# A change to a kernel

A Trainium2 kernel in raw Bass. Each change is traced through the code before it is run; then its result is given, and at the end why.

## The kernel

This version passes the check below. Parts that the changes do not touch are left out, as marked.

~~~python
from collections import namedtuple
from contextlib import ExitStack
import numpy as np
import concourse.bass as bass
from concourse import mybir
F32 = mybir.dt.float32
F32R = mybir.dt.float32r
FP8 = mybir.dt.float8e4
U32 = mybir.dt.uint32
ALU = mybir.AluOpType
ACT = mybir.ActivationFunctionType
AX_X = mybir.AxisListType.X
P = 128
QBLK = 32
FP6_MAX = 7.5
FP6_TO_FP8 = 64.0
SCALE_FLOOR = 1e-30
LN_EPS = 1e-5
LOWEST = -3.0e38
def build(nc, io):
    B, S, D = io.x.shape
    KEYS = io.mask_t.shape[0]
    E = io.wg.shape[1]
    TOP = P
    C = D // P
    GRP = 4
    GT = GRP * P
    N = B * S // P
    G = N // GRP
    GB = G // B
    NB = D // QBLK
    SEG = G * E
    ROWS = B * E
    CB = B * KEYS
    assert D == 512 and KEYS == P and SEG == P and C == GRP and S % GT == 0
    ctx = ExitStack()
    sem_names = """
        c_ident c_misc c_ctx c_vbias c_late c_wq c_wk c_wv c_wf c_wc1 c_wc2
        a_set d_set g_set p_set d_chain g_chain
        p_av p_t1 p_t2 p_t3 p_t4 p_q p_f p_c p_s p_l
        d_x1 d_st1 d_st2 d_st3 d_st4 d_lo1 d_lo2 d_lo3 d_lo4 d_x2 d_x3 d_xs d_q8 d_amax d_s d_shi
        a_xn1 a_xc a_xn3 a_xn4 a_hi1 a_hi2 a_hi3 a_hi4 a_q a_s a_l
        g_r1 g_r2 g_r3 g_r4 g_x1b g_xd g_qlo g_x2b g_slo
        k_top k_cand k_sum k_exp k_tr k_out k_pos a_soft
        a_w d_w g_w p_tok a_thi d_tlo a_h d_hhi g_hlo p_h p_y d_y
    """.split()
    sm = namedtuple("Semaphores", sem_names)(*[ctx.enter_context(nc.semaphore(n)) for n in sem_names])
    XR = 10
    RAW = 3
    WR = 5
    sem_x = [ctx.enter_context(nc.semaphore(f"x_in{i}")) for i in range(XR)]
    sem_mask = [ctx.enter_context(nc.semaphore(f"mask_in{i}")) for i in range(2)]
    sem_seg = [ctx.enter_context(nc.semaphore(f"logits_out{i}")) for i in range(2)]
    sem_bn = [ctx.enter_context(nc.semaphore(f"sums{i}")) for i in range(4)]
    sem_x3 = [ctx.enter_context(nc.semaphore(f"x3_out{i}")) for i in range(2)]
    sem_xn4 = [ctx.enter_context(nc.semaphore(f"xn4_out{i}")) for i in range(2)]
    sem_raw = [ctx.enter_context(nc.semaphore(f"raw_in{i}")) for i in range(RAW)]
    sem_tok = [[ctx.enter_context(nc.semaphore(f"tok_in{i}{b}")) for b in range(B)] for i in range(2)]
    sem_add = [ctx.enter_context(nc.semaphore(f"added{b}")) for b in range(B)]
    top = [-(-nc.sbuf_base // 64) * 64]
    def place(name, shape, dt=F32, at=None):
        size = int(np.prod(shape[1:])) * mybir.dt.size(dt)
        off = top[0] if at is None else at
        if at is None:
            top[0] = off + -(-size // 32) * 32
        return nc.alloc_sbuf_tensor_at(name, shape, dt, offset=off)
    ident = place("ident", [P, P])
    segbase = place("segbase", [P, 1])
    bq = place("bq", [P, C])
    bk = place("bk", [P, C])
    bg = place("bg", [E, 1])
    eps_exp = place("minus_half", [P, 1])
    fbias = place("ffn_bias", [P, D])
    cbias = place("mix_bias", [P, B, D])
    at_seg = top[0]
    seg = place("seg_logits", [P, GT])
    b1 = place("b1", [P, E])
    b2 = place("b2", [P, E])
    b3 = place("b3", [P, E])
    slots = [12, 4, 4, 4]
# ... lines 81 to 127 left out
    KB = 1024
# ... lines 129 to 157 left out
    es = place("es", [ROWS, GB])
    w_raw = [place(f"w_raw{i}", [P, C, D]) for i in range(RAW)]
    w_h = [place(f"w_h{i}", [P, C, D], F32R) for i in range(WR)]
    w_l = [place(f"w_l{i}", [P, C, D], F32R) for i in range(WR)]
    tok = [place(f"tok{i}", [P, B, D]) for i in range(2)]
    tok_h, tok_l = place("tokT_h", [P, C, B * P], F32R), place("tokT_l", [P, C, B * P], F32R)
    h32 = [place(f"h32_{i}", [P, 2 * B * P]) for i in range(2)]
    h_h = [place(f"hT_h{i}", [P, C, B * P], F32R) for i in range(2)]
    h_l = [place(f"hT_l{i}", [P, C, B * P], F32R) for i in range(2)]
    y = [[place(f"y{i}{b}", [P, D]) for b in range(B)] for i in range(2)]
    assert top[0] <= nc.sbuf_usable_end, (top[0], nc.sbuf_usable_end)
    def banks(*names):
        return [ctx.enter_context(nc.psum_tensor(n, [P, GT], F32)) for n in names]
    ps = banks(*[f"bank{i}" for i in range(8)])
    ps_ta, ps_tb, ps_q, ps_av, ps_f, ps_c, ps_s = ps[0], ps[1], ps[2:4], ps[4], ps[5], ps[6], ps[7]
    ps_wf = (ps_ta, ps_av, ps_f, ps_c)
    ps_tok, ps_hid, ps_y = ps[0:2], ps[2:6], ps[6:8]
    def chunked(w):
        return w.rearrange("(c p) n -> p c n", p=P)
    def rows_on_all(v, n):
        return v.rearrange("(a n) -> a n", a=1).to_broadcast([P, n])
    def link(eng, ins, sem, chain):
        chain[0] += 1
        ins.then_inc(sem, 1)
        eng.wait_ge(sem, chain[0])
    def three_passes(pe, out, pairs):
        last = None
        n = 0
        for a_h, a_l, b_h, b_l in pairs:
            for a, b in ((a_h, b_h), (a_h, b_l), (a_l, b_h)):
                last = pe.matmul(out, a, b, start=(n == 0), stop=(n == 3 * len(pairs) - 1))
                n += 1
        return last
    def four_transposes(pe, bank, src):
        for c in range(C):
            last = pe.transpose(bank[:, c * P:(c + 1) * P], src[:, c * P:(c + 1) * P], ident[:, :])
        return last
    def blocks(t):
        return t.rearrange("p (n k) -> p n k", k=QBLK)
    def spread(s, n):
        return s.unsqueeze(2).to_broadcast([P, n, QBLK])
    def in4(bank):
        return bank[:, :].rearrange("p (c t) -> p c t", c=C)
    def batch(k):
        return k // (N // B)
    def cols(j):
        return slice((j % GRP) * P, (j % GRP + 1) * P)
    LAST = N + 3
    def valid(j):
        return 0 <= j < N
    def q_of(n):
        return n // GRP, n % GRP, n
    def q_units(k):
        n = k + GRP + 1
        return q_of(n) if n < N else None
    def scores_of(k):
        g = (k + 1) // GRP
        return g if (k + 1) % GRP == 0 and 0 <= g < G else None
    def logits_of(k):
        g = (k - 6) // GRP
        return g if (k - 6) % GRP == 0 and 0 <= g < G else None
    def counts(order):
        at = {what: n + 1 for n, what in enumerate(order.split())}
        at["all"] = len(order.split())
        return at
    A = counts("wq ctx wk wv k k wc2 cm wf wf wf wf wc1")
    V = counts("wq ctx wk wg mean k k wf8 v v wf wf wf wf cm wc2 bias bias")
    T = counts("k k v v wf wf wf wf mix mix")
    GS = counts("half wv wf wc1")
    order = [(0, 0), (0, 1)]
    for e in range(1, E):
        order += [(e, 0), (e - 1, 2), (e, 1)]
    order += [(E - 1, 2)]
    when = {w: i for i, w in enumerate(order)}
    on_pool = [i < 4 or i % 3 == 2 for i in range(len(order))]
    lo_count = [sum(1 for n in range(i + 1) if on_pool[n] == on_pool[i]) for i in range(len(order))]
    AHEAD = 3
    def lo_done(eng, i):
        eng.wait_ge(sm.g_w if on_pool[i] else sm.d_w, lo_count[i])
    def phase1_over(eng):
        eng.wait_ge(sm.p_c, N)
        eng.wait_ge(sm.p_l, G)
        eng.wait_ge(sm.d_x3, N)
        eng.wait_ge(sm.a_l, G)
        for s in range(2):
            eng.wait_ge(sem_x3[s], 16 * (N // 2))
            eng.wait_ge(sem_xn4[s], 16 * (N // 2))
            eng.wait_ge(sem_seg[s], 16 * (G // 2))
    def setup_over(eng):
        eng.wait_ge(sm.a_set, A["all"])
        eng.wait_ge(sm.d_set, V["all"])
        eng.wait_ge(sm.p_set, T["all"])
    def w1_split(eng):
        eng.wait_ge(sm.g_set, GS["all"])
    def used(eng, i):
        e, layer = order[i]
        if layer == 2:
            eng.wait_ge(sm.p_y, B * (e + 1))
        else:
            eng.wait_ge(sm.p_h, 4 * e + 2 * layer + 2)
    block = ctx.enter_context(nc.Block())
    @block.sync
    def _(sp):
        def load_x(j):
            if j >= XR:
                sp.wait_ge(sm.d_x1, j - XR + 1)
            sp.dma_start(x_in[j % XR][:, :], x_tiles[j]).then_inc(sem_x[j % XR], 16)
        def load_mask(g):
            if g >= 2:
                sp.wait_ge(sm.d_s, g - 1)
            s = (g % GB) * GT
            sp.dma_start(mask[g % 2][:, :], io.mask_t[:, s:s + GT]).then_inc(sem_mask[g % 2], 16)
# ... lines 270 to 300 left out
        sp.dma_start(bg[:, :], io.bg).then_inc(sm.c_late, 16)
        sp.dma_start(segbase[:, :], io.segbase).then_inc(sm.c_late, 16)
        sp.dma_start(fbias[:, :], rows_on_all(io.bf, D)).then_inc(sm.c_late, 16)
        for b in range(B):
            sp.dma_start(cbias[:, b, :], rows_on_all(io.bc, D)).then_inc(sm.c_late, 16)
        for dst, src in ((b1, io.b1), (b2, io.b2), (b3, io.b3)):
            sp.dma_start(dst[:, :], rows_on_all(src, E)).then_inc(sm.c_late, 16)
        for k in range(0, LAST + 1):
            if k + XR < N:
                load_x(k + XR)
            g = k // GRP
            if k % GRP == 0 and 1 < g + 1 < G:
                load_mask(g + 1)
            j = k - 3
            if valid(j):
                sp.wait_ge(sm.d_x3, j + 1)
                sp.dma_start(out_tiles[j], x3[j % 2][:, :]).then_inc(sem_x3[j % 2], 16)
                sp.wait_ge(sm.a_xn4, j + 1)
                sp.dma_start(xn4_tiles[j], xn4[j % 2][:, :]).then_inc(sem_xn4[j % 2], 16)
            g = logits_of(k - 1)
            if g is not None:
                sp.wait_ge(sm.a_l, g + 1)
                first = g // GB * E * GB + g % GB
                sp.dma_start(seg[first:first + (E - 1) * GB + 1:GB, :], lt[:, :]).then_inc(sem_seg[g % 2], 16)
        def load_raw(i):
            e, layer = order[i]
            if i >= RAW:
                sp.wait_ge(sm.a_w, i - RAW + 1)
                lo_done(sp, i - RAW)
            sp.dma_start(w_raw[i % RAW][:, :, :], chunked(io.w[layer][e])).then_inc(sem_raw[i % RAW], 16)
        phase1_over(sp)
        for i in range(RAW):
            load_raw(i)
        sp.wait_ge(sm.k_top, 1)
        sp.wait_ge(sm.a_soft, 1)
        sp.dma_start(cand[:, :, :], pack[:, :]).then_inc(sm.k_cand, 16)
        for i in range(RAW, len(order)):
            load_raw(i)
    @block.tensor
    def _(pe):
        def keep_warm(n, w, bank):
            for _ in range(n):
                pe.matmul(bank[:, :], w[:, 0, 0:P], w[:, 0, :], start=True, stop=True)
        def t1(j):
            pe.wait_ge(sm.a_xn1, j + 1)
            if j == 0:
                pe.wait_ge(sm.c_ident, 16)
            if j >= 10:
                pe.wait_ge(sm.d_lo2, j - 9)
            elif j >= 1:
                pe.wait_ge(sm.d_lo1, j)
            four_transposes(pe, ps_tb, xn1).then_inc(sm.p_t1, 1)
        def t4(j):
            pe.wait_ge(sm.a_xn4, j + 1)
            pe.wait_ge(sm.d_lo3, min(j + 2, N))
            if j >= 1:
                pe.wait_ge(sm.d_lo4, j)
            four_transposes(pe, ps_ta, xn4[j % 2]).then_inc(sm.p_t4, 1)
        def t2(j):
            pe.wait_ge(sm.g_xd, j + 1)
            pe.wait_ge(sm.d_lo1, min(j + 10, N))
            if j >= 1:
                pe.wait_ge(sm.d_lo2, j)
            four_transposes(pe, ps_tb, xd).then_inc(sm.p_t2, 1)
        def t3(j):
            pe.wait_ge(sm.a_xn3, j + 1)
            if j >= 2:
                pe.wait_ge(sm.d_lo4, j - 1)
            elif j >= 1:
                pe.wait_ge(sm.d_lo3, j)
            four_transposes(pe, ps_ta, xn3).then_inc(sm.p_t3, 1)
        def q_chunk(g, c, n):
            if n == 0:
                pe.wait_ge(sm.a_set, A["wq"])
                pe.wait_ge(sm.d_set, V["wq"])
            pe.wait_ge(sm.d_lo1, GRP * (g + 1))
            if n >= 2:
                pe.wait_ge(sm.a_q, n - 1)
            xh, xl = xT1[g % 2]
            e = slice(c * P, (c + 1) * P)
            three_passes(pe, ps_q[n % 2][:, :], [(wq_h[:, d, e], wq_l[:, d, e], xh[:, d, :], xl[:, d, :])
                                                 for d in range(C)]).then_inc(sm.p_q, 1)
        def scores(g):
            b = g // GB
            pe.wait_ge(sm.g_qlo, GRP * (g + 1))
            if g == 0:
                pe.wait_ge(sm.d_set, V["v"])
            pe.wait_ge(sm.a_s, g)
            pe.wait_ge(sm.a_l, max(0, g - 1))
            keys = slice(b * KEYS, (b + 1) * KEYS)
            three_passes(pe, ps_s[:, :], [(k_h[:, c, keys], k_l[:, c, keys], q_h[:, c, :], q_l[:, c, :])
                                          for c in range(C)]).then_inc(sm.p_s, 1)
        def attend(j):
            g, b = j // GRP, batch(j)
            pe.wait_ge(sm.g_slo, g + 1)
            pe.wait_ge(sm.d_x1, j)
            three_passes(pe, ps_av[:, :], [(s_h[:, cols(j)], s_l[:, cols(j)], v_h[:, b, :], v_l[:, b, :])])\
                .then_inc(sm.p_av, 1)
        def ffn(j):
            pe.wait_ge(sm.d_lo2, j + 1)
            pe.wait_ge(sm.d_x2, j)
            three_passes(pe, ps_f[:, :], [(xd_h[:, d, :], xd_l[:, d, :], wf_h[:, d, :], wf_l[:, d, :])
                                          for d in range(C)]).then_inc(sm.p_f, 1)
        def mix(j):
            pe.wait_ge(sm.d_lo3, j + 1)
            pe.wait_ge(sm.d_x3, j)
            three_passes(pe, ps_c[:, :], [(x3_h[:, d, :], x3_l[:, d, :], wc_h[:, d, :], wc_l[:, d, :])
                                          for d in range(C)]).then_inc(sm.p_c, 1)
        def logits(g):
            pe.wait_ge(sm.d_lo4, GRP * (g + 1))
            pe.wait_ge(sm.a_s, min(g + 2, G))
            pe.wait_ge(sm.a_l, g)
            three_passes(pe, ps_s[0:E, :], [(wg_h[:, d, :], wg_l[:, d, :], x4_h[:, d, :], x4_l[:, d, :])
                                            for d in range(C)]).then_inc(sm.p_l, 1)
        def keys():
            pe.wait_ge(sm.a_set, A["wk"])
            pe.wait_ge(sm.d_set, V["wk"])
            for c in range(C):
                e = slice(c * P, (c + 1) * P)
                out = (ps_av, ps_f)[c // 2][:, (c % 2) * CB:(c % 2 + 1) * CB]
                last = three_passes(pe, out, [(tw_h[:, d, e], tw_l[:, d, e], ctx_h[:, d, :], ctx_l[:, d, :])
                                              for d in range(C)])
                if c % 2:
                    last.then_inc(sm.p_set, 1)
        def values():
            pe.wait_ge(sm.a_set, A["wv"])
            pe.wait_ge(sm.g_set, GS["wv"])
            for b in range(B):
                keys = slice(b * KEYS, (b + 1) * KEYS)
                three_passes(pe, (ps_c, ps_s)[b][:, :],
                             [(ctx_h[:, d, keys], ctx_l[:, d, keys], wv_h[:, d, :], wv_l[:, d, :])
                              for d in range(C)]).then_inc(sm.p_set, 1)
        def ffn_weights():
            pe.wait_ge(sm.g_set, GS["wf"])
            pe.wait_ge(sm.d_set, V["v"])
            for kc in range(C):
                for oc in range(C):
                    last = pe.transpose(ps_wf[kc][:, oc * P:(oc + 1) * P],
                                        stage[3][:, oc, kc * P:(kc + 1) * P], ident[:, :])
                last.then_inc(sm.p_set, 1)
        def mean_mix():
            pe.wait_ge(sm.a_set, A["wc2"])
            pe.wait_ge(sm.d_set, V["wc2"])
            for b in range(B):
                three_passes(pe, (ps_av, ps_f)[b][:, :],
                             [(cm_h[:, d * B + b, :], cm_l[:, d * B + b, :], tw_h[:, d, :], tw_l[:, d, :])
                              for d in range(C)]).then_inc(sm.p_set, 1)
# ... lines 448 to 468 left out
        for k in range(LAST + 1):
# ... lines 470 to 481 left out
            if valid(k - 3):
                if not q_units(k):
                    pe.wait_ge(sm.a_q, N)
                    keep_warm(4 if valid(k) else 9, wq_h, ps_q[0])
                t4(k - 3)
            if valid(k):
                t2(k)
            if valid(k + 1):
                attend(k + 1)
            if valid(k - 2):
                mix(k - 2)
            if logits_of(k) is not None:
                if not valid(k):
                    keep_warm(6, wq_h, ps_q[0])
                logits(logits_of(k))
        phase1_over(pe)
        pe.wait_ge(sm.k_sum, 1)
        pe.transpose(ps[1][:, 0:ROWS], top_i[:, :], ident[0:ROWS, 0:ROWS]).then_inc(sm.k_tr, 1)
        pe.wait_ge(sm.k_out, 1)
        pe.transpose(ps[0][:, 0:ROWS], top_v[:, :], ident[0:ROWS, 0:ROWS]).then_inc(sm.k_tr, 1)
        def tokens(e):
            for b in range(B):
                pe.wait_ge(sem_tok[e % 2][b], 16 * (e // 2 + 1))
                if e == 0:
                    pe.wait_ge(sm.k_pos, 2)
                else:
                    pe.wait_ge(sm.d_tlo, B * (e - 1) + b + 1)
                four_transposes(pe, ps_tok[b], tok[e % 2][:, b, :]).then_inc(sm.p_tok, 1)
        def weights(i):
            pe.wait_ge(sm.a_w, i + 1)
            lo_done(pe, i)
            return w_h[i % WR], w_l[i % WR]
        def hidden(e, layer):
            i = when[(e, layer)]
            wh, wl = weights(i)
            if layer == 0:
                pe.wait_ge(sm.d_tlo, B * (e + 1))
                xh, xl = tok_h, tok_l
            else:
                pe.wait_ge(sm.g_hlo, 4 * e + 2)
                xh, xl = h_h[0], h_l[0]
            for pair in range(2):
                n = 4 * e + 2 * layer + pair
                if n >= 4:
                    pe.wait_ge(sm.a_h, n - 3)
                for o in range(2):
                    c = 2 * pair + o
                    f = slice(c * P, (c + 1) * P)
                    last = three_passes(pe, ps_hid[n % 4][:, o * B * P:(o + 1) * B * P],
                                        [(wh[:, d, f], wl[:, d, f], xh[:, d, :], xl[:, d, :]) for d in range(C)])
                last.then_inc(sm.p_h, 1)
        def outputs(e):
            i = when[(e, 2)]
            wh, wl = weights(i)
            pe.wait_ge(sm.g_hlo, 4 * e + 4)
            for b in range(B):
                n = B * e + b
                if e >= 1:
                    pe.wait_ge(sm.d_y, n - 1)
                t = slice(b * P, (b + 1) * P)
                three_passes(pe, ps_y[b][:, :], [(h_h[1][:, d, t], h_l[1][:, d, t], wh[:, d, :], wl[:, d, :])
                                                 for d in range(C)]).then_inc(sm.p_y, 1)
        wh, _ = weights(0)
        pe.wait_ge(sm.k_pos, 2)
        keep_warm(7, wh, ps_y[0])
        tokens(0)
        keep_warm(8, wh, ps_y[0])
        for e in range(E):
            hidden(e, 0)
            if e == 0:
                keep_warm(8, wh, ps_y[0])
            if e + 1 < E:
                tokens(e + 1)
            if e >= 1:
                outputs(e - 1)
            hidden(e, 1)
        pe.wait_ge(sm.a_h, 4 * E - 3)
        keep_warm(12, wh, ps_hid[0])
        outputs(E - 1)
    @block.scalar
    def _(act):
        def norm(which, j, src, dst, sem, g_sem):
            act.wait_ge(g_sem, j + 1)
            r = rstd[which]
            n = j % slots[which]
            act.activation(dst[:, :], src[:, :], ACT.Identity, bias=r[:, n, 2:3], scale=r[:, n, 1:2])\
                .then_inc(sem, 1)
        def hi(sem, dst, src):
            act.activation(dst, src, ACT.Copy).then_inc(sem, 1)
        def setup(what):
            if what == "wq":
# ... lines 573 to 580 left out
            if what == "k":
                act.wait_ge(sm.c_misc, CONSTS)
                kt = s32[:, :].rearrange("p (a t) -> p a t", a=2)
                for c in range(C):
# ... lines 585 to 587 left out
                    ins = act.activation(kt[:, c % 2, :], (ps_av, ps_f)[c // 2][:, (c % 2) * CB:(c % 2 + 1) * CB],
                                         ACT.Relu, bias=bk[:, c:c + 1])
                    if c % 2:
                        ins.then_inc(sm.a_set, 1)
# ... lines 592 to 610 left out
        def norm1(j):
            act.wait_ge(sm.p_t1, j)
            norm(0, j, x_in[j % XR], xn1, sm.a_xn1, sm.g_r1)
        def hi1(j):
            act.wait_ge(sm.p_t1, j + 1)
            act.wait_ge(sm.p_q, max(0, GRP * (j // GRP - 1)))
            hi(sm.a_hi1, xT1[j // GRP % 2][0][:, :, cols(j)], in4(ps_tb))
        def q_relu(g, c, n):
            if n == 0:
                act.wait_ge(sm.c_misc, CONSTS)
            act.wait_ge(sm.p_q, n + 1)
            if n >= 2:
                act.wait_ge(sm.g_qlo, n - 1)
            act.activation(q32[n % 2][:, :], ps_q[n % 2][:, :], ACT.Relu, bias=bq[:, c:c + 1])
            act.wait_ge(sm.p_s, g)
            act.activation(q_h[:, c, :], ps_q[n % 2][:, :], ACT.Relu, bias=bq[:, c:c + 1]).then_inc(sm.a_q, 1)
        def s_relu(g):
            act.wait_ge(sm.p_s, g + 1)
            act.wait_ge(sm.g_slo, g)
            if g == 0:
                act.wait_ge(sm.d_set, V["v"])
            act.activation(s32[:, :], ps_s[:, :], ACT.Relu, scale=float(D) ** -0.5).then_inc(sm.a_s, 1)
        norm1(0)
        hi1(0)
# ... lines 635 to 667 left out
        for k in range(LAST + 1):
# ... lines 669 to 671 left out
            if valid(j):
                act.wait_ge(sm.d_st2, j + 1)
                act.wait_ge(sm.d_q8, j)
                act.activation(xc[:, :], x1[j % 2][:, :], ACT.Identity, bias=mv[1][:, j % 4, 0:1], scale=-1.0)\
                    .then_inc(sm.a_xc, 1)
            j = k - 2
# ... lines 678 to 682 left out
            if g is not None:
# ... lines 684 to 686 left out
                if g >= 1:
                    act.wait_ge(sem_seg[(g - 1) % 2], 16 * ((g - 1) // 2 + 1))
                act.activation(lt[:, :], ps_s[0:E, :], ACT.Identity, bias=bg[:, 0:1]).then_inc(sm.a_l, 1)
            j = k + 9
            if valid(j):
# ... lines 692 to 716 left out
                norm(2, j, x2[j % 2], xn3, sm.a_xn3, sm.g_r3)
            j = k + 10
            if valid(j):
                norm1(j)
        phase1_over(act)
        def split_hi(i):
            act.wait_ge(sem_raw[i % RAW], 16 * (i // RAW + 1))
            if i >= WR:
                used(act, i - WR)
            hi(sm.a_w, w_h[i % WR][:, :, :], w_raw[i % RAW][:, :, :])
        act.wait_ge(sm.k_exp, 1)
        act.activation(exps[:, :], seg[:, :], ACT.Exp, bias=negm[:, 0:1], accum_out=pack[:, 2 * TOP:2 * TOP + 1])\
            .then_inc(sm.a_soft, 1)
        for i in range(AHEAD):
            split_hi(i)
        act.wait_ge(sm.k_exp, 2)
        act.activation(eg[:, :], cand[:, :, 0], ACT.Exp, bias=gmax[:, 1:2]).then_inc(sm.a_soft, 1)
        act.wait_ge(sm.k_exp, 3)
        act.activation(ge[1][:, 0:TOP], top_v[:, :], ACT.Exp, bias=gmax[:, 1:2]).then_inc(sm.a_soft, 1)
        def token_hi(e):
            for b in range(B):
                act.wait_ge(sm.p_tok, B * e + b + 1)
                act.wait_ge(sm.p_h, max(0, 4 * (e - 1) + 2))
                hi(sm.a_thi, tok_h[:, :, b * P:(b + 1) * P], in4(ps_tok[b]))
        def relu(e, layer, pair):
            n = 4 * e + 2 * layer + pair
            act.wait_ge(sm.p_h, n + 1)
            if n >= 2:
                act.wait_ge(sm.g_hlo, n - 1)
            act.activation(h32[n % 2][:, :], ps_hid[n % 4][:, :], ACT.Relu, bias=(b1, b2)[layer][:, e:e + 1])\
                .then_inc(sm.a_h, 1)
        token_hi(0)
        nxt = AHEAD
        for e in range(E):
            if nxt < len(order):
                split_hi(nxt)
                nxt += 1
            relu(e, 0, 0)
            relu(e, 0, 1)
            if e + 1 < E:
                token_hi(e + 1)
            for _ in range(2):
                if nxt < len(order) and e > 0:
                    split_hi(nxt)
                    nxt += 1
            relu(e, 1, 0)
            relu(e, 1, 1)
        assert nxt == len(order)
    @block.vector
    def _(dve):
        chain = [0]
        def then(ins):
            link(dve, ins, sm.d_chain, chain)
        bn_count = [0] * 4
        def sums(which, j, src):
            dve.bn_stats(bn6[which][:, j % 2, :], src[:, :]).then_inc(sem_bn[which], 1)
            bn_count[which] += 1
        def mean_var(which, j, sem):
            dve.wait_ge(sem_bn[which], bn_count[which])
            dve.bn_aggr(mv[which][:, j % slots[which], :], bn6[which][:, j % 2, :]).then_inc(sem, 1)
        def stats(which, j, src, sem):
            sums(which, j, src)
            mean_var(which, j, sem)
        def lo(sem, dst, src, hi_part):
            dve.tensor_tensor(dst, src, hi_part, ALU.subtract).then_inc(sem, 1)
        def quantise_scales(am, r75, sc, rec):
            then(dve.tensor_scalar(sc, am, r75, SCALE_FLOOR, ALU.mult, ALU.max))
            then(dve.reciprocal(rec, sc))
        def setup(what):
            if what == "wg":
                dve.wait_ge(sm.c_misc, CONSTS)
                then(dve.tensor_copy(wg_h[:, :, :], wg_raw[:, :, :]))
                lo(sm.d_set, wg_l[:, :, :], wg_raw[:, :, :], wg_h[:, :, :])
            if what == "wq":
                dve.wait_ge(sm.a_set, A["wq"])
                lo(sm.d_set, wq_l[:, :, :], stage[0][:, :, :], wq_h[:, :, :])
            if what == "ctx":
                dve.wait_ge(sm.a_set, A["ctx"])
                lo(sm.d_set, ctx_l[:, :, :], ctx_raw[:, :, :], ctx_h[:, :, :])
            if what == "wk":
                dve.wait_ge(sm.a_set, A["wk"])
                lo(sm.d_set, tw_l[:, :, :], stage[1][:, :, :], tw_h[:, :, :])
            if what == "k":
                kt = s32[:, :].rearrange("p (a t) -> p a t", a=2)
                for h in range(2):
                    dve.wait_ge(sm.a_set, A["k"] - 1 + h)
                    then(dve.tensor_copy(k_h[:, 2 * h:2 * h + 2, :], kt))
                    lo(sm.d_set, k_l[:, 2 * h:2 * h + 2, :], kt, k_h[:, 2 * h:2 * h + 2, :])
            if what == "v":
                dve.wait_ge(sm.c_vbias, 16)
                for b in range(B):
# ... lines 808 to 811 left out
                    then(dve.tensor_copy(v_h[:, b, :], s32[:, :]))
                    lo(sm.d_set, v_l[:, b, :], s32[:, :], v_h[:, b, :])
            if what == "wf8":
                dve.wait_ge(sm.c_wf, 16)
# ... lines 816 to 824 left out
            if what == "wf":
                for kc in range(C):
                    dve.wait_ge(sm.a_set, A["wf"] - C + 1 + kc)
                    lo(sm.d_set, wf_l[:, kc, :], ps_wf[kc][:, :], wf_h[:, kc, :])
            if what == "mean":
                then(dve.tensor_reduce(cmean[:, :], ctx_raw[:, :, :].rearrange("p c (b t) -> p (c b) t", b=B),
                                       AX_X, ALU.add))
                dve.tensor_scalar(cmean[:, :], cmean[:, :], 1.0 / KEYS, None, ALU.mult).then_inc(sm.d_set, 1)
            if what == "cm":
                dve.wait_ge(sm.a_set, A["cm"])
                lo(sm.d_set, cm_l[:, :, :], cmean[:, :].unsqueeze(2).to_broadcast([P, C * B, P]), cm_h[:, :, :])
            if what == "wc2":
                dve.wait_ge(sm.a_set, A["wc2"])
                lo(sm.d_set, tw_l[:, :, :], stage[1][:, :, :], tw_h[:, :, :])
            if what == "bias":
                dve.wait_ge(sm.c_late, LATE)
                for b in range(B):
# ... lines 842 to 844 left out
        def stats1(j):
            dve.wait_ge(sem_x[j % XR], 16 * (j // XR + 1))
            stats(0, j, x_in[j % XR], sm.d_st1)
        def lo1(j):
            i = j // GRP % 2
            dve.wait_ge(sm.a_hi1, j + 1)
            lo(sm.d_lo1, xT1[i][1][:, :, cols(j)], in4(ps_tb), xT1[i][0][:, :, cols(j)])
        def s_mask(g):
            dve.wait_ge(sm.a_s, g + 1)
            dve.wait_ge(sem_mask[g % 2], 16 * (g // 2 + 1))
            dve.tensor_tensor(s32[:, :], s32[:, :], mask[g % 2][:, :], ALU.add).then_inc(sm.d_s, 1)
            dve.wait_ge(sm.d_s, g + 1)
            dve.wait_ge(sm.p_av, GRP * g)
            dve.tensor_copy(s_h[:, :], s32[:, :]).then_inc(sm.d_shi, 1)
# ... lines 859 to 888 left out
        stats1(9)
        setup("bias")
        setup_over(dve)
        for k in range(LAST + 1):
# ... lines 893 to 935 left out
            if valid(j):
                dve.wait_ge(sm.a_hi3, j + 1)
                lo(sm.d_lo3, x3_l[:, :, :], in4(ps_ta), x3_h[:, :, :])
            j = k + 9
            if valid(j):
# ... lines 941 to 955 left out
            if valid(k - 3):
                j = k - 3
                dve.wait_ge(sm.a_hi4, j + 1)
                lo(sm.d_lo4, x4_l[:, :, cols(j)], in4(ps_ta), x4_h[:, :, cols(j)])
            j = k + 10
            if valid(j):
                mean_var(0, j, sm.d_st1)
            if valid(k):
                dve.wait_ge(sm.a_hi2, k + 1)
                lo(sm.d_lo2, xd_l[:, :, :], in4(ps_tb), xd_h[:, :, :])
        phase1_over(dve)
        last = seg
        for r in range(TOP // 8):
            now = seg if r == 0 else left[r % 3]
            eight = pack[:, 8 * r:8 * r + 8]
            chain[0] += 1
# ... lines 972 to 977 left out
            if r + 1 < TOP // 8:
                then(dve.match_replace(left[(r + 1) % 3][:, :], eight, now[:, :], LOWEST))
            else:
                then(dve.max_index(pos[:, 8 * r:8 * r + 8], eight, now[:, :]))
            last = now
# ... lines 983 to 986 left out
        def put(ins):
            chain[0] += 1
            ins.then_inc(sm.d_chain, 1)
            return chain[0]
        def need(n):
            dve.wait_ge(sm.d_chain, n)
# ... lines 993 to 1000 left out
        while reach:
            def half(t, h, s=reach):
                return t[:, :].rearrange("p (n h s) -> p n h s", h=2, s=s)[:, :, h, :]
            def part(t, s=reach):
                return t[:, 0:TOP].rearrange("p (n s) -> p n s", s=s)
            a, b, c, d = lv[now], li[now], lv[1 - now], li[1 - now]
            stages.append(Stage(half(a, 0), half(a, 1), half(b, 0), half(b, 1),
                                half(c, 0), half(d, 0), half(c, 1), half(d, 1), part))
            now = 1 - now
            reach //= 2
# ... lines 1011 to 1013 left out
        values_done = ids_done = chain[0]
        for i in range(len(stages) + 1):
            v = stages[i] if i < len(stages) else None
            w = stages[i - 1] if i >= 1 else None
            if v:
                need(values_done)
# ... lines 1020 to 1026 left out
                values_done = put(dve.tensor_tensor(v.high_v, v.va, v.vb, ALU.max))
            if w:
                need(minus)
                times = put(dve.tensor_tensor(step, was_a, step, ALU.mult))
            if v and v.low_v is not None:
                values_done = put(dve.tensor_tensor(v.low_v, v.va, v.vb, ALU.min))
            if w:
                need(times)
                if w.low_i is not None:
                    put(dve.tensor_tensor(w.low_i, w.ia, step, ALU.subtract))
                ids_done = put(dve.tensor_tensor(w.high_i, w.ib, step, ALU.add))
            if i == len(stages) - 1:
                need(values_done)
                dve.tensor_copy(gmax[:, 2:3], gmax[:, 1:2]).then_inc(sm.k_exp, 1)
        need(ids_done)
        dve.wait_ge(sm.a_soft, 2)
        dve.tensor_tensor(es[:, :], eg[:, :], cand[:, :, 2 * TOP], ALU.mult).then_inc(sm.k_sum, 1)
        dve.wait_ge(sm.k_sum, 1)
        then(dve.tensor_reduce(gmax[:, 2:3], es[:, :], AX_X, ALU.add))
        then(dve.reciprocal(gmax[:, 3:4], gmax[:, 2:3]))
        dve.wait_ge(sm.k_tr, 1)
        dve.tensor_copy(ids[:, :], ps[1][:, 0:ROWS]).then_inc(sm.k_pos, 1)
        dve.wait_ge(sm.a_soft, 3)
        dve.tensor_scalar(top_v[:, :], ge[1][:, 0:TOP], gmax[:, 3:4], None, ALU.mult).then_inc(sm.k_out, 1)
        dve.wait_ge(sm.k_tr, 2)
        dve.tensor_copy(vals[:, :], ps[0][:, 0:ROWS]).then_inc(sm.k_pos, 1)
        dve.wait_ge(sm.k_pos, 2)
        def split_lo(i):
            if on_pool[i]:
                return
            dve.wait_ge(sm.a_w, i + 1)
            lo(sm.d_w, w_l[i % WR][:, :, :], w_raw[i % RAW][:, :, :], w_h[i % WR][:, :, :])
        def token_lo(e):
            for b in range(B):
                t = slice(b * P, (b + 1) * P)
                dve.wait_ge(sm.a_thi, B * e + b + 1)
                lo(sm.d_tlo, tok_l[:, :, t], in4(ps_tok[b]), tok_h[:, :, t])
        def hidden_hi(e, layer, pair):
            n = 4 * e + 2 * layer + pair
            dve.wait_ge(sm.a_h, n + 1)
            if layer == 0:
                dve.wait_ge(sm.p_h, 4 * e)
            else:
                dve.wait_ge(sm.p_y, B * e)
            src = h32[n % 2][:, :].rearrange("p (a t) -> p a t", a=2)
            dve.tensor_copy(h_h[layer][:, 2 * pair:2 * pair + 2, :], src).then_inc(sm.d_hhi, 1)
        def weighted(e, b):
            dve.wait_ge(sm.p_y, B * e + b + 1)
            if e >= 2:
                dve.wait_ge(sem_add[b], 16 * (e - 1))
            dve.tensor_scalar(y[e % 2][b][:, :], ps_y[b][:, :], b3[:, e:e + 1], vals[:, b * E + e:b * E + e + 1],
                              ALU.add, ALU.mult).then_inc(sm.d_y, 1)
        token_lo(0)
        nxt = AHEAD
        for i in range(nxt):
            split_lo(i)
        for e in range(E):
            if nxt < len(order):
                split_lo(nxt)
                nxt += 1
            hidden_hi(e, 0, 0)
            hidden_hi(e, 0, 1)
            if e + 1 < E:
                token_lo(e + 1)
            for n in range(2):
                if nxt < len(order) and e > 0:
                    split_lo(nxt)
                    nxt += 1
                if e >= 1:
                    weighted(e - 1, n)
            hidden_hi(e, 1, 0)
            hidden_hi(e, 1, 1)
        for b in range(B):
            weighted(E - 1, b)
    @block.gpsimd
    def _(pool):
        chain = [0]
        def then(ins):
            link(pool, ins, sm.g_chain, chain)
        def rstd_of(which, j, d_sem, sem):
            r, m = rstd[which][:, j % slots[which], :], mv[which][:, j % slots[which], :]
            pool.wait_ge(d_sem, j + 1)
            then(pool.tensor_scalar(r[:, 0:1], m[:, 1:2], LN_EPS, None, ALU.add))
            then(pool.tensor_tensor(r[:, 1:2], r[:, 0:1], eps_exp[:, :], ALU.pow))
            if which == 1:
                pool.tensor_scalar(r[:, 2:3], r[:, 1:2], 1.0 / FP6_MAX, None, ALU.mult).then_inc(sem, 1)
            else:
                pool.tensor_scalar(r[:, 2:3], m[:, 0:1], r[:, 1:2], -1.0, ALU.mult, ALU.mult).then_inc(sem, 1)
        def lo(sem, dst, src, hi_part):
            pool.tensor_tensor(dst, src, hi_part, ALU.subtract).then_inc(sem, 1)
        pool.memset(eps_exp[:, :], -0.5).then_inc(sm.g_set, 1)
        pool.wait_ge(sm.g_set, GS["half"])
        def q_lo(g, c, n):
            pool.wait_ge(sm.a_q, n + 1)
            lo(sm.g_qlo, q_l[:, c, :], q32[n % 2][:, :], q_h[:, c, :])
        def s_lo(g):
            pool.wait_ge(sm.d_shi, g + 1)
            lo(sm.g_slo, s_l[:, :], s32[:, :], s_h[:, :])
        def rstd1(j):
            rstd_of(0, j, sm.d_st1, sm.g_r1)
# ... lines 1127 to 1134 left out
        pool.wait_ge(sm.a_set, A["wv"])
        lo(sm.g_set, wv_l[:, :, :], stage[2][:, :, :], wv_h[:, :, :])
        q_lo(*q_of(1))
        rstd1(7)
# ... lines 1139 to 1148 left out
        pool.wait_ge(sm.p_set, T["wf"])
        lo(sm.g_set, wc_l[:, :, :], stage[0][:, :, :], wc_h[:, :, :])
        q_lo(*q_of(4))
        setup_over(pool)
        for k in range(LAST + 1):
            if valid(k):
                rstd_of(1, k, sm.d_st2, sm.g_r2)
            if valid(k - 2):
                j = k - 2
                pool.wait_ge(sm.a_xn3, j + 1)
                pool.tensor_tensor(x2[j % 2][:, :], x2[j % 2][:, :], cbias[:, batch(j), :], ALU.add)\
                    .then_inc(sm.g_x2b, 1)
            if valid(k - 3):
                rstd_of(3, k - 3, sm.d_st4, sm.g_r4)
            if valid(k):
                pool.wait_ge(sm.d_xs, k + 1)
                then(pool.tensor_scalar(xs64[:, :], xs[:, :], FP6_TO_FP8, None, ALU.mult))
                pool.wait_ge(sm.d_q8, k + 1)
                pool.wait_ge(sm.p_t2, k)
                pool.tensor_tensor(blocks(xd[:, :]), blocks(q8[:, :]), spread(xs64[:, :], NB), ALU.mult)\
                    .then_inc(sm.g_xd, 1)
            if valid(k):
                pool.wait_ge(sm.a_xc, k + 1)
                pool.tensor_tensor(x1[k % 2][:, :], x1[k % 2][:, :], fbias[:, :], ALU.add).then_inc(sm.g_x1b, 1)
            if valid(k - 1):
                rstd_of(2, k - 1, sm.d_st3, sm.g_r3)
            g = scores_of(k)
            if g is not None:
                s_lo(g)
            if q_units(k):
                q_lo(*q_units(k))
            if valid(k + 10):
                rstd_of(0, k + 10, sm.d_st1, sm.g_r1)
        phase1_over(pool)
        def split_lo(i):
            if on_pool[i]:
                pool.wait_ge(sm.a_w, i + 1)
                lo(sm.g_w, w_l[i % WR][:, :, :], w_raw[i % RAW][:, :, :], w_h[i % WR][:, :, :])
        def gather(e):
            if e >= 2:
                pool.wait_ge(sm.p_tok, B * (e - 1))
            for b in range(B):
                r = b * E + e
                pool.indirect_dma_start(
                    out=tok[e % 2][:, b, :], out_offset=None, in_=io.xn4,
                    in_offset=bass.IndirectOffsetOnAxis(ap=ids[:, r:r + 1], axis=0),
                ).then_inc(sem_tok[e % 2][b], 16)
        def hidden_lo(e, layer, pair):
            n = 4 * e + 2 * layer + pair
            pool.wait_ge(sm.d_hhi, n + 1)
            src = h32[n % 2][:, :].rearrange("p (a t) -> p a t", a=2)
            part = slice(2 * pair, 2 * pair + 2)
            lo(sm.g_hlo, h_l[layer][:, part, :], src, h_h[layer][:, part, :])
        def add(e):
            for b in range(B):
                r = b * E + e
                pool.wait_ge(sm.d_y, B * e + b + 1)
                if e >= 1:
                    pool.wait_ge(sem_add[b], 16 * e)
                pool.indirect_dma_start(
                    out=out_rows, out_offset=bass.IndirectOffsetOnAxis(ap=ids[:, r:r + 1], axis=0),
                    in_=y[e % 2][b][:, :], in_offset=None, compute_op=ALU.add,
                ).then_inc(sem_add[b], 16)
        out_rows = io.out.rearrange("b s d -> (b s) d")
        for i in range(AHEAD):
            split_lo(i)
        pool.wait_ge(sm.k_pos, 1)
        gather(0)
        gather(1)
        nxt = AHEAD
        for e in range(E):
            if nxt < len(order):
                split_lo(nxt)
                nxt += 1
            hidden_lo(e, 0, 0)
            hidden_lo(e, 0, 1)
            if e + 2 < E:
                gather(e + 2)
            for n in range(2):
                if nxt < len(order) and e > 0:
                    split_lo(nxt)
                    nxt += 1
            if e >= 1:
                add(e - 1)
            hidden_lo(e, 1, 0)
            hidden_lo(e, 1, 1)
        add(E - 1)
        for b in range(B):
            pool.wait_ge(sem_add[b], 16 * E)
    ctx.close()
INPUTS = [
    ("x", "x", None),
    ("ctx_t", "ctx_1024", lambda a: a.reshape(-1, a.shape[-1]).T),
    ("mask_t", "mask_1xSxS2_ff0", lambda a: a[0].T),
    ("wq", "L0_xattn_kernel_q", lambda a: a[0, 0]),
    ("wk", "L0_xattn_kernel_k", lambda a: a[0, 0]),
    ("wv", "L0_xattn_kernel_v", lambda a: a[0, 0]),
    ("bq", "L0_xattn_bias_q", lambda a: a.reshape(-1, P).T),
    ("bk", "L0_xattn_bias_k", lambda a: a.reshape(-1, P).T),
    ("bv", "L0_xattn_bias_v", None),
    ("wf", "L0_ffn_weight", None),
    ("bf", "L0_ffn_bias", None),
    ("wc_t", "L1_xattn_W", lambda a: a.T),
    ("bc", "L1_xattn_b", None),
    ("wg", "L1_ffn_Wg", None),
    ("bg", "L1_ffn_bg", lambda a: a.reshape(-1, 1)),
    ("w1", "L1_ffn_w1", None),
    ("b1", "L1_ffn_b1", lambda a: a[:, 0]),
    ("w2", "L1_ffn_w2", None),
    ("b2", "L1_ffn_b2", lambda a: a[:, 0]),
    ("w3", "L1_ffn_w3", None),
    ("b3", "L1_ffn_b3", lambda a: a[:, 0]),
]
CONSTS = 16 * 3
LATE = 16 * 8
def kernel(**inputs):
# ... lines 1265 to 1268 left out
    for name, of, layout in INPUTS:
        a = np.asarray(inputs[of])
        arrays[name] = np.ascontiguousarray(layout(a) if layout else a)
    arrays["ident"] = np.eye(P, dtype=np.float32)
    p = np.arange(P)
    arrays["segbase"] = (p // 64 * 2048 + p % 4 * 512).astype(np.float32).reshape(P, 1)
    for name, a in arrays.items():
        io[name] = nc.dram_tensor(name, a.shape, mybir.dt.from_np(a.dtype), kind="ExternalInput").ap()
    shape = arrays["x"].shape
    io["w"] = [io["w1"], io["w2"], io["w3"]]
    io["out"] = nc.dram_tensor("out", shape, F32, kind="ExternalOutput").ap()
    io["xn4"] = nc.dram_tensor("xn4", (shape[0] * shape[1], shape[2]), F32, kind="Internal").ap()
    build(nc, namedtuple("Arrays", list(io))(*io.values()))
    r = run_bass_kernel_spmd(nc, [arrays], core_ids=[0])
    return r.results[0]["out"]
~~~

## The check

Each version is built for the chip and then run in the instruction-level simulator with its race detector on. The run must end, and the outputs must be finite and agree with the reference within bounds. A version can fail by a data race, a semaphore race, a deadlock, NaN or inf, wrong values, a read of memory that it has not written, or a refusal by the build. The simulator fills memory that was never written with NaN and refuses most reads of bytes that still belong to an earlier tile.

## Change 1, to the kernel above

~~~diff
--- before.py
+++ after.py
@@ -42,7 +42,7 @@
         a_xn1 a_xc a_xn3 a_xn4 a_hi1 a_hi2 a_hi3 a_hi4 a_q a_s a_l
         g_r1 g_r2 g_r3 g_r4 g_x1b g_xd g_qlo g_x2b g_slo
         k_top k_cand k_sum k_exp k_tr k_out k_pos a_soft
-        a_w d_w g_w p_tok a_thi d_tlo a_h d_hhi g_hlo p_h p_y d_y
+        a_w d_w g_w p_tok a_thi d_tlo a_h d_hlo p_h p_y d_y
     """.split()
     sm = namedtuple("Semaphores", sem_names)(*[ctx.enter_context(nc.semaphore(n)) for n in sem_names])
     XR = 10
@@ -229,11 +229,12 @@
         order += [(e, 0), (e - 1, 2), (e, 1)]
     order += [(E - 1, 2)]
     when = {w: i for i, w in enumerate(order)}
-    on_pool = [i < 4 or i % 3 == 2 for i in range(len(order))]
-    lo_count = [sum(1 for n in range(i + 1) if on_pool[n] == on_pool[i]) for i in range(len(order))]
     AHEAD = 3
     def lo_done(eng, i):
-        eng.wait_ge(sm.g_w if on_pool[i] else sm.d_w, lo_count[i])
+        if i < AHEAD:
+            eng.wait_ge(sm.g_w, i + 1)
+        else:
+            eng.wait_ge(sm.d_w, i - AHEAD + 1)
     def phase1_over(eng):
         eng.wait_ge(sm.p_c, N)
         eng.wait_ge(sm.p_l, G)
@@ -518,7 +519,7 @@
                 pe.wait_ge(sm.d_tlo, B * (e + 1))
                 xh, xl = tok_h, tok_l
             else:
-                pe.wait_ge(sm.g_hlo, 4 * e + 2)
+                pe.wait_ge(sm.d_hlo, 4 * e + 2)
                 xh, xl = h_h[0], h_l[0]
             for pair in range(2):
                 n = 4 * e + 2 * layer + pair
@@ -533,7 +534,7 @@
         def outputs(e):
             i = when[(e, 2)]
             wh, wl = weights(i)
-            pe.wait_ge(sm.g_hlo, 4 * e + 4)
+            pe.wait_ge(sm.d_hlo, 4 * e + 4)
             for b in range(B):
                 n = B * e + b
                 if e >= 1:
@@ -742,9 +743,15 @@
             n = 4 * e + 2 * layer + pair
             act.wait_ge(sm.p_h, n + 1)
             if n >= 2:
-                act.wait_ge(sm.g_hlo, n - 1)
-            act.activation(h32[n % 2][:, :], ps_hid[n % 4][:, :], ACT.Relu, bias=(b1, b2)[layer][:, e:e + 1])\
-                .then_inc(sm.a_h, 1)
+                act.wait_ge(sm.d_hlo, n - 1)
+            bias = (b1, b2)[layer][:, e:e + 1]
+            act.activation(h32[n % 2][:, :], ps_hid[n % 4][:, :], ACT.Relu, bias=bias)
+            if layer == 0:
+                act.wait_ge(sm.p_h, 4 * e)
+            else:
+                act.wait_ge(sm.p_y, B * e)
+            src = ps_hid[n % 4][:, :].rearrange("p (a t) -> p a t", a=2)
+            act.activation(h_h[layer][:, 2 * pair:2 * pair + 2, :], src, ACT.Relu, bias=bias).then_inc(sm.a_h, 1)
         token_hi(0)
         nxt = AHEAD
         for e in range(E):
@@ -1052,8 +1059,6 @@
         dve.tensor_copy(vals[:, :], ps[0][:, 0:ROWS]).then_inc(sm.k_pos, 1)
         dve.wait_ge(sm.k_pos, 2)
         def split_lo(i):
-            if on_pool[i]:
-                return
             dve.wait_ge(sm.a_w, i + 1)
             lo(sm.d_w, w_l[i % WR][:, :, :], w_raw[i % RAW][:, :, :], w_h[i % WR][:, :, :])
         def token_lo(e):
@@ -1061,15 +1066,12 @@
                 t = slice(b * P, (b + 1) * P)
                 dve.wait_ge(sm.a_thi, B * e + b + 1)
                 lo(sm.d_tlo, tok_l[:, :, t], in4(ps_tok[b]), tok_h[:, :, t])
-        def hidden_hi(e, layer, pair):
+        def hidden_lo(e, layer, pair):
             n = 4 * e + 2 * layer + pair
             dve.wait_ge(sm.a_h, n + 1)
-            if layer == 0:
-                dve.wait_ge(sm.p_h, 4 * e)
-            else:
-                dve.wait_ge(sm.p_y, B * e)
             src = h32[n % 2][:, :].rearrange("p (a t) -> p a t", a=2)
-            dve.tensor_copy(h_h[layer][:, 2 * pair:2 * pair + 2, :], src).then_inc(sm.d_hhi, 1)
+            part = slice(2 * pair, 2 * pair + 2)
+            lo(sm.d_hlo, h_l[layer][:, part, :], src, h_h[layer][:, part, :])
         def weighted(e, b):
             dve.wait_ge(sm.p_y, B * e + b + 1)
             if e >= 2:
@@ -1078,14 +1080,12 @@
                               ALU.add, ALU.mult).then_inc(sm.d_y, 1)
         token_lo(0)
         nxt = AHEAD
-        for i in range(nxt):
-            split_lo(i)
         for e in range(E):
             if nxt < len(order):
                 split_lo(nxt)
                 nxt += 1
-            hidden_hi(e, 0, 0)
-            hidden_hi(e, 0, 1)
+            hidden_lo(e, 0, 0)
+            hidden_lo(e, 0, 1)
             if e + 1 < E:
                 token_lo(e + 1)
             for n in range(2):
@@ -1094,8 +1094,8 @@
                     nxt += 1
                 if e >= 1:
                     weighted(e - 1, n)
-            hidden_hi(e, 1, 0)
-            hidden_hi(e, 1, 1)
+            hidden_lo(e, 1, 0)
+            hidden_lo(e, 1, 1)
         for b in range(B):
             weighted(E - 1, b)
     @block.gpsimd
@@ -1180,10 +1180,6 @@
             if valid(k + 10):
                 rstd_of(0, k + 10, sm.d_st1, sm.g_r1)
         phase1_over(pool)
-        def split_lo(i):
-            if on_pool[i]:
-                pool.wait_ge(sm.a_w, i + 1)
-                lo(sm.g_w, w_l[i % WR][:, :, :], w_raw[i % RAW][:, :, :], w_h[i % WR][:, :, :])
         def gather(e):
             if e >= 2:
                 pool.wait_ge(sm.p_tok, B * (e - 1))
@@ -1193,12 +1189,6 @@
                     out=tok[e % 2][:, b, :], out_offset=None, in_=io.xn4,
                     in_offset=bass.IndirectOffsetOnAxis(ap=ids[:, r:r + 1], axis=0),
                 ).then_inc(sem_tok[e % 2][b], 16)
-        def hidden_lo(e, layer, pair):
-            n = 4 * e + 2 * layer + pair
-            pool.wait_ge(sm.d_hhi, n + 1)
-            src = h32[n % 2][:, :].rearrange("p (a t) -> p a t", a=2)
-            part = slice(2 * pair, 2 * pair + 2)
-            lo(sm.g_hlo, h_l[layer][:, part, :], src, h_h[layer][:, part, :])
         def add(e):
             for b in range(B):
                 r = b * E + e
@@ -1211,27 +1201,16 @@
                 ).then_inc(sem_add[b], 16)
         out_rows = io.out.rearrange("b s d -> (b s) d")
         for i in range(AHEAD):
-            split_lo(i)
+            pool.wait_ge(sm.a_w, i + 1)
+            lo(sm.g_w, w_l[i % WR][:, :, :], w_raw[i % RAW][:, :, :], w_h[i % WR][:, :, :])
         pool.wait_ge(sm.k_pos, 1)
         gather(0)
         gather(1)
-        nxt = AHEAD
         for e in range(E):
-            if nxt < len(order):
-                split_lo(nxt)
-                nxt += 1
-            hidden_lo(e, 0, 0)
-            hidden_lo(e, 0, 1)
             if e + 2 < E:
                 gather(e + 2)
-            for n in range(2):
-                if nxt < len(order) and e > 0:
-                    split_lo(nxt)
-                    nxt += 1
             if e >= 1:
                 add(e - 1)
-            hidden_lo(e, 1, 0)
-            hidden_lo(e, 1, 1)
         add(E - 1)
         for b in range(B):
             pool.wait_ge(sem_add[b], 16 * E)
~~~

### Trace

1. Hunks in order.
- Names: `d_hhi` and `g_hlo` go, `d_hlo` comes.
- `lo_done`: weight 0..2 waits on `g_w`, the rest on `d_w` with `i - AHEAD + 1`. `on_pool` and `lo_count` go.
- PE `hidden`, `outputs`: wait on `d_hlo`.
- ACT `relu`: a second activation writes `h_h` from bank `ps_hid[n % 4]`, with waits on `p_h` or `p_y` before it.
- DVE: `split_lo` is unconditional from i=3; `hidden_hi` becomes `hidden_lo`, writing `h_l`; the pre-loop split goes.
- Pool: only weights 0..2, the gathers and the adds remain.
The kernel and setup are partly left out.

2. Names. The printed lines hold no remaining `g_hlo`, `d_hhi`, `on_pool` or `lo_count`. `hidden_lo` is defined inside the vector block and called there. There is one semaphore fewer and no new buffer.

3. Sizes. `SEG = G * E` with G = N/4 does not alone fix E. `SEG == P` with segbase's stride (`p // 64 * 2048 + p % 4 * 512`) gives B=2, GB=4, G=8, E=16, N=32, so `order` has 48 entries: 0:(0,0), 1:(0,1), 2:(1,0), 3:(0,2), 4:(1,1), 5:(2,0), 6:(1,2), 7:(2,1), and last 47:(15,2).

4. Weight counts. Pool increments `g_w` to 3 for i=0,1,2. DVE starts with `nxt = AHEAD`, so i=3 gives `d_w`=1, i=4 gives 2, and i=47 gives 45. `lo_done(3)` wants 1, `lo_done(47)` wants 45. DVE loop e=0 takes i=3; loop e takes 3e+1, 3e+2, 3e+3; e=15 takes 46 and 47, then the guard stops it. ACT makes the same sequence and its assert `nxt == len(order)` holds. The counts match.

5. Is a weight slot reused too soon? `load_raw(3)` waits `a_w` 1 and `g_w` 1; `load_raw(6)` waits `a_w` 4 and `d_w` 1. Both readers of `w_raw[i % 3]` are covered. For `w_l[0]` at i=5, DVE waits `a_w` 6, and ACT raised that only after `used(act, 0)`, `p_h` >= 2. PE had waited for `g_w` 1 before those matmuls, so pool's old write is also ordered. The change of writer from pool to DVE is covered by that chain.

6. Is `h32` complete when `a_h` rises? ACT writes `h32` without an increment, then `h_h` with `.then_inc(sm.a_h, 1)`. The Trainium skill's PSUM page describes the ScalarE queue as strict FIFO, with engine-attached updates firing at completion. The same construction stands in `q_relu`: `q32` unmarked, `q_h` marked `a_q`, then the pool reads both. There is no read of `h32` by ACT itself. The second activation takes its source from PSUM, so no same-engine read-after-write arises.

7. `h32` reuse. n=2 waits `d_hlo` >= 1, so DVE's n=0 read is over. n=63 waits 62, which covers n=61. The wait precedes the first activation, which is the one that writes `h32`.

8. `h_h` reuse. Layer 0 of e=1 (n=4,5) waits `p_h` >= 4: all matmuls of e=0 layer 1, the readers of `h_h[0]`, are done. Layer 1 of e=1 waits `p_y` >= 2, so `outputs(0)` has finished with `h_h[1]`. DVE's own earlier read of `h_h` (n-4) is covered by `d_hlo` >= n-1. DVE lost its `p_h`/`p_y` waits before writing `h_l`; it now waits `a_h` >= n+1, raised by an instruction behind those ACT waits. The order is kept by `act.wait_ge(sm.p_y, B * e)` and its sibling.

9. PSUM banks. ACT now reads `ps_hid[n % 4]` twice. PE rewrites the bank at n+4 after `a_h` >= n+1, and `a_h` is on the second read. `hidden_lo` on DVE touches SBUF only, so no second engine meets ACT there. The tail `keep_warm(12, wh, ps_hid[0])` waits `4 * E - 3` = 61, i.e. n=60, again the second read.

10. PE reads of `h_h`/`h_l`. `hidden(e,1)` waits `d_hlo` >= 4e+2, both layer 0 pairs; `outputs(e)` waits 4e+4. Each `d_hlo` follows `a_h`, so both halves are written. All increments of `d_hlo` come from DVE in order.

11. Deadlock, e=0. ACT `split_hi(3)` needs raw 3, whose load needs `g_w` 1 from the pool: available. DVE `split_lo(3)` then runs, then `hidden_lo(0,0,*)` on `a_h` 1 and 2. PE `tokens(1)` needs `gather(1)`, issued before the pool loop, and `d_tlo` 1, 2. ACT `token_hi(1)` and DVE `token_lo(1)` follow. `hidden(0,1)` needs `d_hlo` 2: met.

12. Deadlock, e=1. DVE order: split 4, `hidden_lo` n=4,5, `token_lo(2)`, split 5, `weighted(0,0)`, split 6, `weighted(0,1)`, n=6,7. PE: `hidden(1,0)`, `tokens(2)`, `outputs(0)` (needs `d_w` 1, `d_hlo` 4), `hidden(1,1)` (needs `d_w` 2, `d_hlo` 6). Split 5 and 6 need ACT's, which need `p_h` 2 and 4 and raw loads gated by `g_w` 3 and `d_w` 1. ACT `relu(1,1,0)` waits `p_y` 2, and `outputs(0)` is ahead of `hidden(1,1)` on PE. No cycle.

13. Middle and last trips. At e, `outputs(e-1)` needs weight 3e, split in DVE loop e-1, and `d_y` >= 2e-2 at b=1, given by `weighted(e-2,1)` in DVE loop e-1. ACT's i=3e+3 waits `used` of 3e-2 = (e-1,1), `p_h` >= 4e, already reached. At e=15 PE's `outputs(15)` needs `d_w` 45 and `d_hlo` 64; DVE reaches both before its final `weighted`.

14. Pool running ahead. Does `gather(e+2)` overwrite `tok` early? It waits `p_tok` >= 2(e+1), so `tokens(e)` is done, and its semaphore wait is over. `add(e-1)` waits `d_y` and the earlier `sem_add`; `weighted(e)` waits `sem_add` 16(e-1) before rewriting `y[e % 2]`. Neither leaned on the removed `hidden_lo`.

15. A doubtful place: the tail `keep_warm` reads `w_h[0]`, slot 0. For 48 entries slot 0's last user is i=45, (14,2): read by `outputs(14)`, whose `weights(45)` wait precedes. Nothing rewrites slot 0 later. The early `keep_warm` after `hidden(0,0)` precedes `split_hi(5)`, since ACT first passes `relu(1,0,0)` with `p_h` 5.

16. Operands and values. The new activation has a PSUM source viewed as [P,2,256], an F32R SBUF destination and a per-partition bias; `hi` and `q_relu` use these forms. `h_h` is the rounding of the same relu that `h32` holds, and `h_l = h32 - h_h` restores the remainder. The DVE subtract has SBUF inputs on all partitions.

17. Weighing. No fault was found. The riskiest new access is ACT's write of `h_h[layer]`, closed by the `p_h`/`p_y` waits moved just before it; next is the unmarked `h32` write, closed by `a_h` on the following ACT instruction. The forecast is a pass.

Verdict before the run: it passes the check (chance of passing: 91 in 100).

### Result

The version passed the check. It also gave the right result on a Trainium2 chip.

## Why change 1 passed

A near version deadlocked:

~~~text
DeadlockException: Deadlock detected!
simulate(): machine quiescent with 17 timeline(s) still parked — deadlock:
  core 0 I-10782: parked on SemWait { wait: SyncWait { sync_type: semaphore, id: 173, ant_name: Some("p_tok"), wait_mode: sem_ge_imm, wait_value: Some(2), wait_reg: None }, receive_overhead_ns: 8 }
  core 0 I-3369: parked on SemWait { wait: SyncWait { sync_type: semaphore, id: 172, ant_name: Some("d_w"), wait_mode: sem_ge_imm, wait_value: Some(1), wait_reg: None }, receive_overhead_ns: 12 }
[cut]
~~~

From that version to this one:

~~~diff
--- before.py
+++ after.py
@@ -43,5 +43,5 @@
         g_r1 g_r2 g_r3 g_r4 g_x1b g_xd g_qlo g_x2b g_slo
         k_top k_cand k_sum k_exp k_tr k_out k_pos a_soft
-        a_w d_w p_tok a_thi d_tlo a_h d_hlo p_h p_y d_y
+        a_w d_w g_w p_tok a_thi d_tlo a_h d_hlo p_h p_y d_y
     """.split()
     sm = namedtuple("Semaphores", sem_names)(*[ctx.enter_context(nc.semaphore(n)) for n in sem_names])
@@ -231,4 +231,9 @@
     when = {w: i for i, w in enumerate(order)}
     AHEAD = 3
+    def lo_done(eng, i):
+        if i < AHEAD:
+            eng.wait_ge(sm.g_w, i + 1)
+        else:
+            eng.wait_ge(sm.d_w, i - AHEAD + 1)
     def phase1_over(eng):
         eng.wait_ge(sm.p_c, N)
@@ -323,5 +328,5 @@
             if i >= RAW:
                 sp.wait_ge(sm.a_w, i - RAW + 1)
-                sp.wait_ge(sm.d_w, i - RAW + 1)
+                lo_done(sp, i - RAW)
             sp.dma_start(w_raw[i % RAW][:, :, :], chunked(io.w[layer][e])).then_inc(sem_raw[i % RAW], 16)
         phase1_over(sp)
@@ -506,5 +511,5 @@
         def weights(i):
             pe.wait_ge(sm.a_w, i + 1)
-            pe.wait_ge(sm.d_w, i + 1)
+            lo_done(pe, i)
             return w_h[i % WR], w_l[i % WR]
         def hidden(e, layer):
@@ -1076,6 +1081,4 @@
         token_lo(0)
         nxt = AHEAD
-        for i in range(nxt):
-            split_lo(i)
         for e in range(E):
             if nxt < len(order):
@@ -1198,4 +1201,7 @@
                 ).then_inc(sem_add[b], 16)
         out_rows = io.out.rearrange("b s d -> (b s) d")
+        for i in range(AHEAD):
+            pool.wait_ge(sm.a_w, i + 1)
+            lo(sm.g_w, w_l[i % WR][:, :, :], w_raw[i % RAW][:, :, :], w_h[i % WR][:, :, :])
         pool.wait_ge(sm.k_pos, 1)
         gather(0)
~~~

The easiest place to break was the start of the expert phase. PE runs `wh, _ = weights(0)` before `tokens(0)`. ACT's `token_hi(0)` needs `p_tok`, and DVE's `token_lo(0)` needs `a_thi`. The low part of weight 0 must therefore come from a queue that is not behind `token_lo(0)`.

In the passing version Pool, once past `phase1_over(pool)`, makes parts 0..2 after only `pool.wait_ge(sm.a_w, i + 1)`, before `k_pos` and the gathers. ACT issues those three `split_hi` calls before `token_hi(0)`. `lo_done` sends PE and SP to `g_w` for them, so `g_w` reaches 1 without any token.

The near version had `for i in range(nxt): split_lo(i)` on DVE after `token_lo(0)`, and `weights` waited for `d_w` of `i + 1`. The cycle is PE on `d_w`, DVE on `a_thi`, ACT on `p_tok`. The message shows a wait for `d_w` to reach 1, which fits PE's `weights(0)` and also SP's `load_raw(3)`. Its wait for `p_tok` to reach 2 is likely Pool's `gather(2)`, a victim, since ACT's first wait is for 1. The excerpt is cut, so the engines are read from the code.

The rule comes from the code: each queue stops at its first unmet wait. The original kernel was protected by `i < 4` in `on_pool`, with Pool splitting 0..2 before its gathers.

The trace in hindsight. Steps 11 to 13 carry the no-deadlock claim and their counts recompute: `d_w` ends at 45 and `d_hlo` at 64. So does step 15's: `order[45]` is (14,2). Step 11 calls `g_w` 1 available but starts at `split_hi(3)`. It never walks `weights(0)` ahead of `tokens(0)`, the one place the near version shows to be fatal. Step 3 infers B, E and N from `segbase` and the assert, since input shapes are not printed. The pass settles the doubts on the double PSUM read and the unmarked `h32` write for the simulator; the chip's right result is one further run.

To carry over. When split work moves between engine queues, walk the prologue too: check that the first item a consumer waits for is not queued behind a step that needs that consumer's next output.
